# Uneven split chunks and a reordered start-up for the recurrent two-tower kernel, with reordered waits in the delta path

A Trainium2 kernel in raw Bass, reviewed for correctness before it was run.

## The reference

~~~python
import numpy as np
import jax
import jax.numpy as jnp
def _softmax(x, axis=-1):
    return jax.nn.softmax(x, axis=axis)
def _gelu(x):
    return jax.nn.gelu(x, approximate=True)
def _silu(x):
    return jax.nn.silu(x)
def _sigmoid(x):
    return jax.nn.sigmoid(x)
def _layernorm(x, axis=-1, eps=1e-05):
    m = jnp.mean(x, axis=axis, keepdims=True)
    v = jnp.var(x, axis=axis, keepdims=True)
    return (x - m) / jnp.sqrt(v + eps)
def _scatter_add(tgt, idx, src, axis=0):
    return tgt.at[idx].add(src)
def _segment_sum(src, seg, n):
    return jax.ops.segment_sum(src, seg, n)
kernel_name = 'mk_rec_standalone_d1_rec_r8_79db5d'
def setup_inputs(seed: int=0):
    np.random.seed(seed)
    _w = jnp.asarray
    def _rec_inputs():
        import jax
        import jax.numpy as jnp
        _rk = jax.random.key(seed)
        r_feats = -0.000596345 + 1.00056 * jax.random.normal(jax.random.fold_in(_rk, 1), (512, 128, 12), jnp.float32)
        return r_feats
    r_feats = _rec_inputs()
    def _L0_rec_setup():
        import jax, jax.numpy as jnp
        import numpy as np
        B, N, HID = (256, 128, 128)
        N_FLAT, N_PATH = (4, 8)
        DELTA_IDX = 3
        NEG = 0.2
        def _leaky(x):
            return jnp.where(x >= 0, x, NEG * x)
        def _tower(x, w_in, b_in, blocks):
            h = _leaky(x @ w_in + b_in)
            for w1, b1, w2, b2 in blocks:
                h = _leaky(_leaky(h @ w1 + b1) @ w2 + b2 + h)
            return h
        key = jax.random.key(seed)
        ks = iter(jax.random.split(key, 32))
        def W(i, o):
            return jax.random.normal(next(ks), (i, o), jnp.float32) / np.float32(np.sqrt(i))
        def bvec(o):
            return jax.random.normal(next(ks), (o,), jnp.float32) * 0.01
        inp = {'feats': jax.random.normal(next(ks), (B, N, N_FLAT + N_PATH), jnp.float32)}
        inp.update(fw_in=W(N_FLAT, HID), fb_in=bvec(HID), fr1_w1=W(HID, HID), fr1_b1=bvec(HID), fr1_w2=W(HID, HID), fr1_b2=bvec(HID), fr2_w1=W(HID, HID), fr2_b1=bvec(HID), fr2_w2=W(HID, HID), fr2_b2=bvec(HID))
        inp.update(pw_in=W(N_PATH, HID), pb_in=bvec(HID), pr1_w1=W(HID, HID), pr1_b1=bvec(HID), pr1_w2=W(HID, HID), pr1_b2=bvec(HID), pr2_w1=W(HID, HID), pr2_b1=bvec(HID), pr2_w2=W(HID, HID), pr2_b2=bvec(HID))
        inp.update(cw1=W(2 * HID, HID), cb1=bvec(HID), cw2=W(HID, 1), cb2=bvec(1))
        return inp
    _L0_rec_all = _L0_rec_setup()
    _L0_rec_in = {k: v for k, v in _L0_rec_all.items() if k in ('fw_in', 'fb_in', 'fr1_w1', 'fr1_b1', 'fr1_w2', 'fr1_b2', 'fr2_w1', 'fr2_b1', 'fr2_w2', 'fr2_b2', 'pw_in', 'pb_in', 'pr1_w1', 'pr1_b1', 'pr1_w2', 'pr1_b2', 'pr2_w1', 'pr2_b1', 'pr2_w2', 'pr2_b2', 'cw1', 'cb1', 'cw2', 'cb2')}
    del _L0_rec_all
    return {'r_feats': r_feats, 'L0_rec_fw_in': _L0_rec_in['fw_in'], 'L0_rec_fb_in': _L0_rec_in['fb_in'], 'L0_rec_fr1_w1': _L0_rec_in['fr1_w1'], 'L0_rec_fr1_b1': _L0_rec_in['fr1_b1'], 'L0_rec_fr1_w2': _L0_rec_in['fr1_w2'], 'L0_rec_fr1_b2': _L0_rec_in['fr1_b2'], 'L0_rec_fr2_w1': _L0_rec_in['fr2_w1'], 'L0_rec_fr2_b1': _L0_rec_in['fr2_b1'], 'L0_rec_fr2_w2': _L0_rec_in['fr2_w2'], 'L0_rec_fr2_b2': _L0_rec_in['fr2_b2'], 'L0_rec_pw_in': _L0_rec_in['pw_in'], 'L0_rec_pb_in': _L0_rec_in['pb_in'], 'L0_rec_pr1_w1': _L0_rec_in['pr1_w1'], 'L0_rec_pr1_b1': _L0_rec_in['pr1_b1'], 'L0_rec_pr1_w2': _L0_rec_in['pr1_w2'], 'L0_rec_pr1_b2': _L0_rec_in['pr1_b2'], 'L0_rec_pr2_w1': _L0_rec_in['pr2_w1'], 'L0_rec_pr2_b1': _L0_rec_in['pr2_b1'], 'L0_rec_pr2_w2': _L0_rec_in['pr2_w2'], 'L0_rec_pr2_b2': _L0_rec_in['pr2_b2'], 'L0_rec_cw1': _L0_rec_in['cw1'], 'L0_rec_cb1': _L0_rec_in['cb1'], 'L0_rec_cw2': _L0_rec_in['cw2'], 'L0_rec_cb2': _L0_rec_in['cb2']}
def reference(r_feats, L0_rec_fw_in, L0_rec_fb_in, L0_rec_fr1_w1, L0_rec_fr1_b1, L0_rec_fr1_w2, L0_rec_fr1_b2, L0_rec_fr2_w1, L0_rec_fr2_b1, L0_rec_fr2_w2, L0_rec_fr2_b2, L0_rec_pw_in, L0_rec_pb_in, L0_rec_pr1_w1, L0_rec_pr1_b1, L0_rec_pr1_w2, L0_rec_pr1_b2, L0_rec_pr2_w1, L0_rec_pr2_b1, L0_rec_pr2_w2, L0_rec_pr2_b2, L0_rec_cw1, L0_rec_cb1, L0_rec_cw2, L0_rec_cb2):
    import jax
    import jax.numpy as jnp
    def _L0_rec_ref(feats, fw_in, fb_in, fr1_w1, fr1_b1, fr1_w2, fr1_b2, fr2_w1, fr2_b1, fr2_w2, fr2_b2, pw_in, pb_in, pr1_w1, pr1_b1, pr1_w2, pr1_b2, pr2_w1, pr2_b1, pr2_w2, pr2_b2, cw1, cb1, cw2, cb2):
        import jax, jax.numpy as jnp
        import numpy as np
        B, N, HID = (256, 128, 128)
        N_FLAT, N_PATH = (4, 8)
        DELTA_IDX = 3
        NEG = 0.2
        def _leaky(x):
            return jnp.where(x >= 0, x, NEG * x)
        def _tower(x, w_in, b_in, blocks):
            h = _leaky(x @ w_in + b_in)
            for w1, b1, w2, b2 in blocks:
                h = _leaky(_leaky(h @ w1 + b1) @ w2 + b2 + h)
            return h
        batch, n, _ = feats.shape
        flat_blocks = [(fr1_w1, fr1_b1, fr1_w2, fr1_b2), (fr2_w1, fr2_b1, fr2_w2, fr2_b2)]
        path_blocks = [(pr1_w1, pr1_b1, pr1_w2, pr1_b2), (pr2_w1, pr2_b1, pr2_w2, pr2_b2)]
        def step(prev_delta, xk):
            fk, k = xk
            d = jnp.where(k == 0, fk[:, DELTA_IDX], jax.lax.stop_gradient(prev_delta))
            fk = fk.at[:, DELTA_IDX].set(d)
            fe = _tower(fk[:, :N_FLAT], fw_in, fb_in, flat_blocks)
            pe = _tower(fk[:, N_FLAT:], pw_in, pb_in, path_blocks)
            h = _leaky(jnp.concatenate([fe, pe], axis=-1) @ cw1 + cb1)
            delta = jax.nn.sigmoid(h @ cw2 + cb2)[:, 0]
            return (delta, delta)
        xs = (jnp.swapaxes(feats, 0, 1), jnp.arange(n))
        _, deltas = jax.lax.scan(step, jnp.zeros((batch,), feats.dtype), xs)
        return jnp.swapaxes(deltas, 0, 1)
    y = _L0_rec_ref(r_feats, L0_rec_fw_in, L0_rec_fb_in, L0_rec_fr1_w1, L0_rec_fr1_b1, L0_rec_fr1_w2, L0_rec_fr1_b2, L0_rec_fr2_w1, L0_rec_fr2_b1, L0_rec_fr2_w2, L0_rec_fr2_b2, L0_rec_pw_in, L0_rec_pb_in, L0_rec_pr1_w1, L0_rec_pr1_b1, L0_rec_pr1_w2, L0_rec_pr1_b2, L0_rec_pr2_w1, L0_rec_pr2_b1, L0_rec_pr2_w2, L0_rec_pr2_b2, L0_rec_cw1, L0_rec_cb1, L0_rec_cw2, L0_rec_cb2)
    return y
_drawn_inputs = setup_inputs
def setup_inputs(seed=0):
    import zlib
    import numpy as np
    out = dict(_drawn_inputs(seed))
    spreads = {}
    factors = {'L0_rec_fb_in': 23.907,
     'L0_rec_fr1_b1': 46.548,
     'L0_rec_fr1_b2': 32.406,
     'L0_rec_fr2_b1': 8.0,
     'L0_rec_fr2_b2': 8.0,
     'L0_rec_pb_in': 25.603,
     'L0_rec_pr1_b1': 32.746,
     'L0_rec_pr1_b2': 30.726,
     'L0_rec_pr2_b1': 35.856,
     'L0_rec_pr2_b2': 31.703,
     'L0_rec_cb1': 30.625}
    for name, (base, spread) in spreads.items():
        noise = np.random.default_rng([zlib.crc32(name.encode()), seed]).standard_normal(out[name].shape)
        drawn = base * np.exp(spread * noise) if base else spread * noise
        out[name] = jnp.asarray(drawn.astype(out[name].dtype))
    for name, factor in factors.items():
        out[name] = (out[name] * factor).astype(out[name].dtype)
    return out
~~~

## The kernel before

This version passed the check below.

~~~python
import numpy as np
import concourse.bass as bass
from concourse import mybir
from contextlib import ExitStack
STEPS, BATCH, FEATS, HID = 128, 512, 12, 128
N_FLAT, DELTA = 4, 3
NEG = 0.2
GROUPS = 2
G = BATCH // GROUPS
QUAD = 32
CHUNKS = 4
CHUNK_STEPS = STEPS // CHUNKS
CHUNK_COLS = CHUNK_STEPS * FEATS * BATCH // 128
HIDDEN = ["fr1_w1", "fr1_w2", "fr2_w1", "fr2_w2", "pr1_w1", "pr1_w2", "pr2_w1", "pr2_w2", "cw1_flat", "cw1_path"]
COLUMNS = ["fr1_b1", "fr1_b2", "fr2_b1", "fr2_b2", "pr1_b1", "pr1_b2", "pr2_b1", "pr2_b2", "cb1", "cw2", "delta_w"]
LEAD = 3
def build(nc, x, x_hi, x_lo, w, out):
    fp32, fp32r = mybir.dt.float32, mybir.dt.float32r
    ALU, ACT = mybir.AluOpType, mybir.ActivationFunctionType
    ctx = ExitStack()
    with ctx:
        def sb(name, shape, dt=fp32):
            return ctx.enter_context(nc.sbuf_tensor(name, shape, dt))
        def bank(name):
            return ctx.enter_context(nc.psum_tensor(name, [128, 512], fp32))
        def sem(name):
            return ctx.enter_context(nc.semaphore(name))
        def per_group(name):
            return [sem(f"{name}_{g}") for g in range(GROUPS)]
        hidden_w = sb("hidden_w", [HID, len(HIDDEN) * HID])
        weight = {n: hidden_w[:, i * HID:(i + 1) * HID] for i, n in enumerate(HIDDEN)}
        columns_sb = sb("columns_sb", [HID, len(COLUMNS)])
        column = {n: columns_sb[:, i:i + 1] for i, n in enumerate(COLUMNS)}
        cb2_col, cw2_rep = sb("cb2_col", [HID, 1]), sb("cw2_rep", [HID, HID])
        in_raw, in_split = sb("in_raw", [128, 2 * HID]), sb("in_split", [128, 2 * HID], fp32r)
        flat_in_w, path_in_w = in_split[:, 0:HID], in_split[:, HID:2 * HID]
        chunk_x = [sb(f"chunk_x{c}", [128, CHUNK_COLS]) for c in range(CHUNKS)]
        chunk_hi = [sb(f"chunk_hi{c}", [128, CHUNK_COLS], fp32r) for c in range(CHUNKS)]
        chunk_lo = [sb(f"chunk_lo{c}", [128, CHUNK_COLS], fp32r) for c in range(CHUNKS)]
        x_flat = [sb(f"x_flat{p}", [128, BATCH], fp32r) for p in range(2)]
        x_path = [sb(f"x_path{p}", [128, BATCH], fp32r) for p in range(2)]
        p_in, p_mid1, p_mid2 = sb("p_in", [HID, BATCH]), sb("p_mid1", [HID, BATCH]), sb("p_mid2", [HID, BATCH])
        p_t1, p_t2 = sb("p_t1", [HID, BATCH]), sb("p_t2", [HID, BATCH])
        p_sum1, p_sum2 = sb("p_sum1", [HID, BATCH]), sb("p_sum2", [HID, BATCH])
        p_res1 = [sb(f"p_res1_{p}", [HID, BATCH]) for p in range(2)]
        p_res2 = [sb(f"p_res2_{p}", [HID, BATCH]) for p in range(2)]
        f_t, f_in, f_mid1, f_mid2, f_res1, f_res2, head = (
            [sb(f"{n}_{g}", [HID, G]) for g in range(GROUPS)]
            for n in ("f_t", "f_in", "f_mid1", "f_mid2", "f_res1", "f_res2", "head"))
        delta = [sb(f"delta{p}", [HID, BATCH]) for p in range(2)]
        ps_flat = [bank(f"ps_flat{g}") for g in range(GROUPS)]
        ps_head = [bank(f"ps_head{g}") for g in range(GROUPS)]
        ps_path1, ps_path2 = bank("ps_path1"), bank("ps_path2")
        def layer(b, g):
            return b[g][:, 0:G]
        def second(b, g):
            return b[g][:, G:2 * G]
        def cols(t, g):
            return t[:, g * G:(g + 1) * G]
        s_in_zero, s_pads, s_in_loaded, s_in_hi, s_in_split = (
            sem(n) for n in ("s_in_zero", "s_pads", "s_in_loaded", "s_in_hi", "s_in_split"))
        s_w_loaded, s_columns, s_cw2, s_delta0 = (sem(n) for n in ("s_w_loaded", "s_columns", "s_cw2", "s_delta0"))
        s_chunk_loaded, s_chunk_hi, s_chunk_split, s_chunk_stored = (
            [sem(f"{n}{c}") for c in range(CHUNKS)]
            for n in ("s_chunk_loaded", "s_chunk_hi", "s_chunk_split", "s_chunk_stored"))
        s_x_flat = [sem(f"s_x_flat{p}") for p in range(2)]
        s_x_path = [sem(f"s_x_path{p}") for p in range(2)]
        s_stored = sem("s_stored")
        s_p_in_mm, s_p_in_t, s_p_in_h, s_p1a_mm, s_p1a_t, s_p1a_h, s_p1b_mm, s_p1b_t, s_p1b_h = (sem(n) for n in (
            "s_p_in_mm", "s_p_in_t", "s_p_in_h", "s_p1a_mm", "s_p1a_t", "s_p1a_h", "s_p1b_mm", "s_p1b_t", "s_p1b_h"))
        s_p2a_mm, s_p2a_t, s_p2a_h, s_p2b_mm, s_p2b_t, s_p2b_h = (sem(n) for n in (
            "s_p2a_mm", "s_p2a_t", "s_p2a_h", "s_p2b_mm", "s_p2b_t", "s_p2b_h"))
        s_f_in_mm, s_f_in_t, s_f_in_h, s_f1a_mm, s_f1a_t, s_f1a_h, s_f1b_mm, s_f1b_t, s_f1b_h = (
            per_group(n) for n in ("s_f_in_mm", "s_f_in_t", "s_f_in_h", "s_f1a_mm", "s_f1a_t", "s_f1a_h",
                                   "s_f1b_mm", "s_f1b_t", "s_f1b_h"))
        s_f2a_mm, s_f2a_t, s_f2a_h, s_f2b_mm, s_f2b_t, s_f2b_h = (
            per_group(n) for n in ("s_f2a_mm", "s_f2a_t", "s_f2a_h", "s_f2b_mm", "s_f2b_t", "s_f2b_h"))
        s_head_mm, s_head_t, s_head_h, s_out_mm, s_delta = (
            per_group(n) for n in ("s_head_mm", "s_head_t", "s_head_h", "s_out_mm", "s_delta"))
        x_rows = x.rearrange("s f b -> (s f b)").rearrange("(r n) -> r n", n=CHUNK_COLS)
        hi_rows = x_hi.rearrange("s f b -> (s f b)").rearrange("(r n) -> r n", n=CHUNK_COLS)
        lo_rows = x_lo.rearrange("s f b -> (s f b)").rearrange("(r n) -> r n", n=CHUNK_COLS)
        block = ctx.enter_context(nc.Block())
        def exists(k):
            return not isinstance(k, int) or 0 <= k < STEPS
        def bodies(eng, body):
            for k in range(-LEAD, 2):
                body(k, k % 2)
            with eng.Fori(2, STEPS - 5, 2) as k:
                body(k, 0)
                body(k + 1, 1)
            for k in range(STEPS - 4, STEPS):
                body(k, k % 2)
        @block.sync
        def _(sp):
            def load_x(tile, loaded, rows, k, par):
                for q, part in enumerate((x_hi, x_hi, x_lo, x_lo)):
                    sp.dma_start(tile[par][q * QUAD + rows.start:q * QUAD + rows.stop, :].bitcast(fp32),
                                 part[bass.ds(k, 1), rows, :].rearrange("a f b -> (a f) b")).then_inc(loaded[par], 16)
            def load_path(k, par):
                if not exists(k):
                    return
                if exists(k - 2):
                    sp.wait_ge(s_p_in_mm, k - 1)
                load_x(x_path, s_x_path, slice(N_FLAT, FEATS), k, par)
            def load_flat(k, par):
                if not exists(k):
                    return
                if exists(k - 2):
                    for g in range(GROUPS):
                        sp.wait_ge(s_f_in_mm[g], k - 1)
                load_x(x_flat, s_x_flat, slice(0, DELTA), k, par)
            def store_delta(k, par):
                if not exists(k):
                    return
                for g in range(GROUPS):
                    sp.wait_ge(s_delta[g], k + 1)
                sp.dma_start(out[bass.ds(k, 1), :], delta[par][0:1, :]).then_inc(s_stored, 16)
            def load_chunk(c):
                sp.dma_start(chunk_x[c][:, :], x_rows[c * 128:(c + 1) * 128, :]).then_inc(s_chunk_loaded[c], 16)
            def store_chunk(c):
                sp.wait_ge(s_chunk_split[c], 1)
                sp.dma_start(hi_rows[c * 128:(c + 1) * 128, :],
                             chunk_hi[c][:, :].bitcast(fp32)).then_inc(s_chunk_stored[c], 16)
                sp.dma_start(lo_rows[c * 128:(c + 1) * 128, :],
                             chunk_lo[c][:, :].bitcast(fp32)).then_inc(s_chunk_stored[c], 16)
            def body(k, par):
                load_path(k, par)
                load_flat(k - 2, par)
                store_delta(k - 5, 1 - par)
            load_chunk(0)
            sp.dma_start(hidden_w[:, :], w["hidden"]).then_inc(s_w_loaded, 16)
            sp.dma_start(delta[1][:, :], x[0, DELTA:DELTA + 1, :].to_broadcast([HID, BATCH])).then_inc(s_delta0, 16)
            for c in range(1, CHUNKS):
                load_chunk(c)
            sp.wait_ge(s_pads, 2)
            store_chunk(0)
            sp.wait_ge(s_chunk_stored[0], 32)
            for k in range(6):
                body(k, k % 2)
            for c in range(1, CHUNKS):
                store_chunk(c)
            for c in range(CHUNKS):
                sp.wait_ge(s_chunk_stored[c], 32)
                with sp.Fori(max(6, c * CHUNK_STEPS), (c + 1) * CHUNK_STEPS - 1, 2) as k:
                    body(k, 0)
                    body(k + 1, 1)
            for k in range(STEPS, STEPS + 5):
                body(k, k % 2)
            sp.wait_ge(s_stored, 16 * STEPS)
        @block.gpsimd
        def _(pool):
            pool.memset(in_raw[:, :], 0.0).then_inc(s_in_zero, 1)
            for tile in x_flat + x_path:
                last = pool.memset(tile[:, :].bitcast(fp32), 0.0)
            last.then_inc(s_pads, 1)
            pool.wait_ge(s_pads, 1)
            for tile in x_flat + x_path:
                last = pool.memset(tile[0:2 * QUAD, :].bitcast(fp32), 1.0)
            last.then_inc(s_pads, 1)
            pool.wait_ge(s_pads, 2)
            for c in range(1, CHUNKS):
                pool.wait_ge(s_chunk_loaded[c], 16)
                pool.tensor_copy(chunk_hi[c][:, :], chunk_x[c][:, :]).then_inc(s_chunk_hi[c], 1)
                pool.wait_ge(s_chunk_hi[c], 1)
                pool.tensor_tensor(chunk_lo[c][:, :], chunk_x[c][:, :], chunk_hi[c][:, :].bitcast(fp32),
                                   ALU.subtract).then_inc(s_chunk_split[c], 1)
        @block.scalar
        def _(act):
            act.dma_start(columns_sb[:, :], w["columns"]).then_inc(s_columns, 16)
            act.dma_start(cb2_col[:, :], w["cb2"].rearrange("(p a) -> p a", a=1).to_broadcast([HID, 1]))\
               .then_inc(s_columns, 16)
            act.wait_ge(s_in_zero, 1)
            for q in range(4):
                act.dma_start(in_raw[q * QUAD:q * QUAD + FEATS + 1, :], w["inputs"]).then_inc(s_in_loaded, 16)
            act.preload_act_table(ACT.Sigmoid)
            act.wait_ge(s_columns, 32)
            def identity(dst, src, bias):
                return act.activation(dst, src, ACT.Identity, bias=bias)
            def path_in(k):
                if exists(k):
                    act.wait_ge(s_p_in_mm, k + 1)
                    act.activation(p_t1[:, :], ps_path1[:, :], ACT.Identity).then_inc(s_p_in_t, 1)
            def path_1a(k):
                if exists(k):
                    act.wait_ge(s_p1a_mm, k + 1)
                    identity(p_t1[:, :], ps_path1[:, :], column["pr1_b1"]).then_inc(s_p1a_t, 1)
            def path_2a(k):
                if exists(k):
                    act.wait_ge(s_p2a_mm, k + 1)
                    identity(p_t2[:, :], ps_path2[:, :], column["pr2_b1"]).then_inc(s_p2a_t, 1)
            def flat_1a(k, g):
                if exists(k):
                    act.wait_ge(s_f1a_mm[g], k + 1)
                    identity(f_t[g][:, :], layer(ps_flat, g), column["fr1_b1"]).then_inc(s_f1a_t[g], 1)
            def flat_2a(k, g):
                if exists(k):
                    act.wait_ge(s_f2a_mm[g], k + 1)
                    identity(f_t[g][:, :], layer(ps_flat, g), column["fr2_b1"]).then_inc(s_f2a_t[g], 1)
            def combine(k, g):
                if exists(k):
                    act.wait_ge(s_head_mm[g], k + 1)
                    identity(f_t[g][:, :], layer(ps_head, g), column["cb1"]).then_inc(s_head_t[g], 1)
            def output(k, par, g):
                if exists(k):
                    if exists(k - 1):
                        act.wait_ge(s_stored, 16 * k)
                    act.wait_ge(s_out_mm[g], k + 1)
                    act.activation(cols(delta[par], g), second(ps_head, g), ACT.Sigmoid,
                                   bias=cb2_col[:, :]).then_inc(s_delta[g], 1)
            def body(k, par):
                flat_1a(k, 0)
                flat_1a(k, 1)
                path_1a(k + 2)
                flat_2a(k, 0)
                flat_2a(k, 1)
                combine(k, 0)
                combine(k, 1)
                output(k, par, 0)
                output(k, par, 1)
                path_in(k + 3)
                path_2a(k + 2)
            bodies(act, body)
        @block.vector
        def _(dve):
            dve.wait_ge(s_chunk_loaded[0], 16)
            dve.tensor_copy(chunk_hi[0][:, :], chunk_x[0][:, :]).then_inc(s_chunk_hi[0], 1)
            dve.wait_ge(s_chunk_hi[0], 1)
            dve.tensor_tensor(chunk_lo[0][:, :], chunk_x[0][:, :], chunk_hi[0][:, :].bitcast(fp32),
                              ALU.subtract).then_inc(s_chunk_split[0], 1)
            dve.wait_ge(s_in_loaded, 64)
            dve.tensor_copy(in_split[:, :], in_raw[:, :]).then_inc(s_in_hi, 1)
            dve.wait_ge(s_in_hi, 1)
            for q in (1, 3):
                rows = slice(q * QUAD, (q + 1) * QUAD)
                dve.tensor_tensor(in_split[rows, :], in_raw[rows, :], in_split[rows, :].bitcast(fp32),
                                  ALU.subtract).then_inc(s_in_split, 1)
            dve.wait_ge(s_columns, 32)
            dve.tensor_copy(cw2_rep[:, :], column["cw2"].to_broadcast([HID, HID])).then_inc(s_cw2, 1)
            def leaky(dst, src):
                return dve.scalar_tensor_tensor(dst, src, NEG, src, ALU.mult, ALU.max)
            def add(dst, products, bias, old):
                return dve.scalar_tensor_tensor(dst, products, bias, old, ALU.add, ALU.add)
            def path_in(k):
                if exists(k):
                    dve.wait_ge(s_p_in_t, k + 1)
                    leaky(p_in[:, :], p_t1[:, :]).then_inc(s_p_in_h, 1)
            def path_1a(k):
                if exists(k):
                    dve.wait_ge(s_p1a_t, k + 1)
                    leaky(p_mid1[:, :], p_t1[:, :]).then_inc(s_p1a_h, 1)
            def path_1b_sum(k):
                if exists(k):
                    dve.wait_ge(s_p1b_mm, k + 1)
                    add(p_sum1[:, :], ps_path1[:, :], column["pr1_b2"], p_in[:, :]).then_inc(s_p1b_t, 1)
            def path_1b(k, par):
                if exists(k):
                    dve.wait_ge(s_p1b_t, k + 1)
                    leaky(p_res1[par][:, :], p_sum1[:, :]).then_inc(s_p1b_h, 1)
            def path_2a(k):
                if exists(k):
                    dve.wait_ge(s_p2a_t, k + 1)
                    leaky(p_mid2[:, :], p_t2[:, :]).then_inc(s_p2a_h, 1)
            def path_2b_sum(k, par):
                if exists(k):
                    dve.wait_ge(s_p2b_mm, k + 1)
                    add(p_sum2[:, :], ps_path2[:, :], column["pr2_b2"], p_res1[par][:, :]).then_inc(s_p2b_t, 1)
            def path_2b(k, par):
                if exists(k):
                    dve.wait_ge(s_p2b_t, k + 1)
                    leaky(p_res2[par][:, :], p_sum2[:, :]).then_inc(s_p2b_h, 1)
            def flat_in(k, par, g):
                if exists(k):
                    dve.wait_ge(s_f_in_mm[g], k + 1)
                    if exists(k - 1):
                        dve.wait_ge(s_delta[g], k)
                    else:
                        dve.wait_ge(s_delta0, 16)
                    dve.scalar_tensor_tensor(f_t[g][:, :], cols(delta[1 - par], g), column["delta_w"],
                                             second(ps_flat, g), ALU.mult, ALU.add).then_inc(s_f_in_t[g], 1)
                    dve.wait_ge(s_f_in_t[g], k + 1)
                    leaky(f_in[g][:, :], f_t[g][:, :]).then_inc(s_f_in_h[g], 1)
            def flat_1a(k, g):
                if exists(k):
                    dve.wait_ge(s_f1a_t[g], k + 1)
                    leaky(f_mid1[g][:, :], f_t[g][:, :]).then_inc(s_f1a_h[g], 1)
            def flat_1b(k, g):
                if exists(k):
                    dve.wait_ge(s_f1b_mm[g], k + 1)
                    add(f_t[g][:, :], layer(ps_flat, g), column["fr1_b2"], f_in[g][:, :]).then_inc(s_f1b_t[g], 1)
                    dve.wait_ge(s_f1b_t[g], k + 1)
                    leaky(f_res1[g][:, :], f_t[g][:, :]).then_inc(s_f1b_h[g], 1)
            def flat_2a(k, g):
                if exists(k):
                    dve.wait_ge(s_f2a_t[g], k + 1)
                    leaky(f_mid2[g][:, :], f_t[g][:, :]).then_inc(s_f2a_h[g], 1)
            def flat_2b(k, g):
                if exists(k):
                    dve.wait_ge(s_f2b_mm[g], k + 1)
                    add(f_t[g][:, :], layer(ps_flat, g), column["fr2_b2"], f_res1[g][:, :]).then_inc(s_f2b_t[g], 1)
                    dve.wait_ge(s_f2b_t[g], k + 1)
                    leaky(f_res2[g][:, :], f_t[g][:, :]).then_inc(s_f2b_h[g], 1)
            def combine(k, g):
                if exists(k):
                    dve.wait_ge(s_head_t[g], k + 1)
                    leaky(head[g][:, :], f_t[g][:, :]).then_inc(s_head_h[g], 1)
            def body(k, par):
                flat_in(k, par, 0)
                flat_in(k, par, 1)
                path_in(k + 2)
                flat_1a(k, 0)
                path_2a(k + 1)
                flat_1a(k, 1)
                flat_1b(k, 0)
                flat_1b(k, 1)
                path_1a(k + 2)
                flat_2a(k, 0)
                path_2b_sum(k + 1, 1 - par)
                flat_2a(k, 1)
                flat_2b(k, 0)
                flat_2b(k, 1)
                path_1b_sum(k + 2)
                combine(k, 0)
                path_1b(k + 2, par)
                combine(k, 1)
                path_2b(k + 1, 1 - par)
            bodies(dve, body)
        @block.tensor
        def _(pe):
            def product(dst, w_name, src):
                return pe.matmul(dst, weight[w_name], src, start=True, stop=True)
            def filled(k, par):
                return 32 * k + (64 if par == 0 else 32)
            def path_in(k, par):
                if exists(k):
                    pe.wait_ge(s_x_path[par], filled(k, par))
                    if exists(k - 1):
                        pe.wait_ge(s_p1b_t, k)
                    pe.matmul(ps_path1[:, :], path_in_w, x_path[par][:, :], start=True, stop=True)\
                      .then_inc(s_p_in_mm, 1)
            def path_1a(k, g):
                if exists(k):
                    if g == 0:
                        pe.wait_ge(s_p_in_h, k + 1)
                        product(cols(ps_path1, g), "pr1_w1", cols(p_in, g))
                    else:
                        product(cols(ps_path1, g), "pr1_w1", cols(p_in, g)).then_inc(s_p1a_mm, 1)
            def path_1b(k, g):
                if exists(k):
                    if g == 0:
                        pe.wait_ge(s_p1a_h, k + 1)
                        product(cols(ps_path1, g), "pr1_w2", cols(p_mid1, g))
                    else:
                        product(cols(ps_path1, g), "pr1_w2", cols(p_mid1, g)).then_inc(s_p1b_mm, 1)
            def path_2a(k, par, g):
                if exists(k):
                    if g == 0:
                        pe.wait_ge(s_p1b_h, k + 1)
                        if exists(k - 1):
                            pe.wait_ge(s_p2b_t, k)
                        product(cols(ps_path2, g), "pr2_w1", cols(p_res1[par], g))
                    else:
                        product(cols(ps_path2, g), "pr2_w1", cols(p_res1[par], g)).then_inc(s_p2a_mm, 1)
            def path_2b(k, g):
                if exists(k):
                    if g == 0:
                        pe.wait_ge(s_p2a_h, k + 1)
                        product(cols(ps_path2, g), "pr2_w2", cols(p_mid2, g))
                    else:
                        product(cols(ps_path2, g), "pr2_w2", cols(p_mid2, g)).then_inc(s_p2b_mm, 1)
            def flat_in(k, par, g):
                if exists(k):
                    pe.wait_ge(s_x_flat[par], filled(k, par))
                    pe.matmul(second(ps_flat, g), flat_in_w, cols(x_flat[par], g), start=True, stop=True)\
                      .then_inc(s_f_in_mm[g], 1)
            def flat_1a(k, g):
                if exists(k):
                    pe.wait_ge(s_f_in_h[g], k + 1)
                    product(layer(ps_flat, g), "fr1_w1", f_in[g][:, :]).then_inc(s_f1a_mm[g], 1)
            def flat_1b(k, g):
                if exists(k):
                    pe.wait_ge(s_f1a_h[g], k + 1)
                    product(layer(ps_flat, g), "fr1_w2", f_mid1[g][:, :]).then_inc(s_f1b_mm[g], 1)
            def flat_2a(k, g):
                if exists(k):
                    pe.wait_ge(s_f1b_h[g], k + 1)
                    product(layer(ps_flat, g), "fr2_w1", f_res1[g][:, :]).then_inc(s_f2a_mm[g], 1)
            def flat_2b(k, g):
                if exists(k):
                    pe.wait_ge(s_f2a_h[g], k + 1)
                    product(layer(ps_flat, g), "fr2_w2", f_mid2[g][:, :]).then_inc(s_f2b_mm[g], 1)
            def combine_path(k, par, g):
                if exists(k):
                    pe.wait_ge(s_p2b_h, k + 1)
                    pe.matmul(layer(ps_head, g), weight["cw1_path"], cols(p_res2[par], g), start=True, stop=False)
            def combine_flat(k, g):
                if exists(k):
                    pe.wait_ge(s_f2b_h[g], k + 1)
                    pe.matmul(layer(ps_head, g), weight["cw1_flat"], f_res2[g][:, :], start=False, stop=True)\
                      .then_inc(s_head_mm[g], 1)
            def output(k, g):
                if exists(k):
                    pe.wait_ge(s_head_h[g], k + 1)
                    pe.matmul(second(ps_head, g), cw2_rep[:, :], head[g][:, :], start=True, stop=True)\
                      .then_inc(s_out_mm[g], 1)
            def body(k, par):
                flat_1a(k, 0)
                combine_path(k, par, 0)
                flat_1a(k, 1)
                path_1a(k + 2, 0)
                flat_1b(k, 0)
                path_1a(k + 2, 1)
                flat_1b(k, 1)
                path_2b(k + 1, 0)
                flat_2a(k, 0)
                path_2b(k + 1, 1)
                flat_2a(k, 1)
                path_1b(k + 2, 0)
                flat_2b(k, 0)
                path_1b(k + 2, 1)
                flat_2b(k, 1)
                combine_flat(k, 0)
                combine_path(k, par, 1)
                combine_flat(k, 1)
                flat_in(k + 1, 1 - par, 0)
                flat_in(k + 1, 1 - par, 1)
                output(k, 0)
                path_2a(k + 2, par, 0)
                output(k, 1)
                path_in(k + 3, 1 - par)
                path_2a(k + 2, par, 1)
            pe.wait_ge(s_in_split, 2)
            pe.wait_ge(s_w_loaded, 16)
            pe.wait_ge(s_cw2, 1)
            bodies(pe, body)
def kernel(**inputs):
    import concourse.bacc as bacc
    from concourse.bass_utils import run_bass_kernel_spmd
    nc = bacc.Bacc("TRN2", target_bir_lowering=False, num_devices=1)
    x_host = np.ascontiguousarray(np.transpose(inputs["r_feats"], (1, 2, 0)))
    given = {name.replace("L0_rec_", ""): a for name, a in inputs.items()}
    given["cw1_flat"], given["cw1_path"] = given["cw1"][0:HID], given["cw1"][HID:2 * HID]
    given["delta_w"] = given["fw_in"][DELTA]
    hidden = np.concatenate([given[n] for n in HIDDEN], axis=1)
    columns = np.stack([np.reshape(given[n], (HID,)) for n in COLUMNS], axis=1)
    in_w = np.zeros((FEATS + 1, 2 * HID), np.float32)
    in_w[0:DELTA, 0:HID] = given["fw_in"][0:DELTA]
    in_w[N_FLAT:FEATS, HID:2 * HID] = given["pw_in"]
    in_w[FEATS, 0:HID], in_w[FEATS, HID:2 * HID] = given["fb_in"], given["pb_in"]
    arrays = {"x": x_host, "hidden": hidden, "columns": columns, "inputs": in_w, "cb2": np.asarray(given["cb2"])}
    dram = {n: nc.dram_tensor(n, a.shape, mybir.dt.float32, kind="ExternalInput").ap() for n, a in arrays.items()}
    x = dram.pop("x")
    x_hi = nc.dram_tensor("x_hi", x_host.shape, mybir.dt.float32, kind="Internal").ap()
    x_lo = nc.dram_tensor("x_lo", x_host.shape, mybir.dt.float32, kind="Internal").ap()
    out = nc.dram_tensor("out", (STEPS, BATCH), mybir.dt.float32, kind="ExternalOutput").ap()
    build(nc, x, x_hi, x_lo, dram, out)
    result = run_bass_kernel_spmd(nc, [arrays], core_ids=[0])
    return np.ascontiguousarray(np.transpose(result.results[0]["out"], (1, 0)))
~~~

## The change

The change shortens the time before the first step can run. The features are split into high and low parts in chunks of 8, 24, 48 and 48 steps instead of four of 32, so the first chunk is loaded, split and stored sooner. The input-layer weights now come through the sync queue right behind the first chunk, and the larger chunk loads are issued after the path feature loads of steps 0 and 1. Inside the recurrence, two pairs of semaphore waits swap places so that each instruction waits last on the other semaphore of its pair.

~~~diff
--- before.py
+++ after.py
@@ -7,11 +7,12 @@
 NEG = 0.2
 GROUPS = 2
 G = BATCH // GROUPS
 QUAD = 32
-CHUNKS = 4
-CHUNK_STEPS = STEPS // CHUNKS
-CHUNK_COLS = CHUNK_STEPS * FEATS * BATCH // 128
+CHUNK_STEPS = [8, 24, 48, 48]
+CHUNKS = len(CHUNK_STEPS)
+CHUNK_FIRST = [sum(CHUNK_STEPS[:c]) for c in range(CHUNKS)]
+CHUNK_COLS = [n * FEATS * BATCH // 128 for n in CHUNK_STEPS]
 HIDDEN = ["fr1_w1", "fr1_w2", "fr2_w1", "fr2_w2", "pr1_w1", "pr1_w2", "pr2_w1", "pr2_w2", "cw1_flat", "cw1_path"]
 COLUMNS = ["fr1_b1", "fr1_b2", "fr2_b1", "fr2_b2", "pr1_b1", "pr1_b2", "pr2_b1", "pr2_b2", "cb1", "cw2", "delta_w"]
 LEAD = 3
 def build(nc, x, x_hi, x_lo, w, out):
@@ -33,11 +34,11 @@
         column = {n: columns_sb[:, i:i + 1] for i, n in enumerate(COLUMNS)}
         cb2_col, cw2_rep = sb("cb2_col", [HID, 1]), sb("cw2_rep", [HID, HID])
         in_raw, in_split = sb("in_raw", [128, 2 * HID]), sb("in_split", [128, 2 * HID], fp32r)
         flat_in_w, path_in_w = in_split[:, 0:HID], in_split[:, HID:2 * HID]
-        chunk_x = [sb(f"chunk_x{c}", [128, CHUNK_COLS]) for c in range(CHUNKS)]
-        chunk_hi = [sb(f"chunk_hi{c}", [128, CHUNK_COLS], fp32r) for c in range(CHUNKS)]
-        chunk_lo = [sb(f"chunk_lo{c}", [128, CHUNK_COLS], fp32r) for c in range(CHUNKS)]
+        chunk_x = [sb(f"chunk_x{c}", [128, CHUNK_COLS[c]]) for c in range(CHUNKS)]
+        chunk_hi = [sb(f"chunk_hi{c}", [128, CHUNK_COLS[c]], fp32r) for c in range(CHUNKS)]
+        chunk_lo = [sb(f"chunk_lo{c}", [128, CHUNK_COLS[c]], fp32r) for c in range(CHUNKS)]
         x_flat = [sb(f"x_flat{p}", [128, BATCH], fp32r) for p in range(2)]
         x_path = [sb(f"x_path{p}", [128, BATCH], fp32r) for p in range(2)]
         p_in, p_mid1, p_mid2 = sb("p_in", [HID, BATCH]), sb("p_mid1", [HID, BATCH]), sb("p_mid2", [HID, BATCH])
         p_t1, p_t2 = sb("p_t1", [HID, BATCH]), sb("p_t2", [HID, BATCH])
@@ -76,11 +77,11 @@
         s_f2a_mm, s_f2a_t, s_f2a_h, s_f2b_mm, s_f2b_t, s_f2b_h = (
             per_group(n) for n in ("s_f2a_mm", "s_f2a_t", "s_f2a_h", "s_f2b_mm", "s_f2b_t", "s_f2b_h"))
         s_head_mm, s_head_t, s_head_h, s_out_mm, s_delta = (
             per_group(n) for n in ("s_head_mm", "s_head_t", "s_head_h", "s_out_mm", "s_delta"))
-        x_rows = x.rearrange("s f b -> (s f b)").rearrange("(r n) -> r n", n=CHUNK_COLS)
-        hi_rows = x_hi.rearrange("s f b -> (s f b)").rearrange("(r n) -> r n", n=CHUNK_COLS)
-        lo_rows = x_lo.rearrange("s f b -> (s f b)").rearrange("(r n) -> r n", n=CHUNK_COLS)
+        def chunk_rows(features, c):
+            return features[CHUNK_FIRST[c]:CHUNK_FIRST[c] + CHUNK_STEPS[c], :, :]\
+                .rearrange("s f b -> (s f b)").rearrange("(r n) -> r n", n=CHUNK_COLS[c])
         block = ctx.enter_context(nc.Block())
         def exists(k):
             return not isinstance(k, int) or 0 <= k < STEPS
         def bodies(eng, body):
@@ -116,34 +117,39 @@
                 for g in range(GROUPS):
                     sp.wait_ge(s_delta[g], k + 1)
                 sp.dma_start(out[bass.ds(k, 1), :], delta[par][0:1, :]).then_inc(s_stored, 16)
             def load_chunk(c):
-                sp.dma_start(chunk_x[c][:, :], x_rows[c * 128:(c + 1) * 128, :]).then_inc(s_chunk_loaded[c], 16)
+                sp.dma_start(chunk_x[c][:, :], chunk_rows(x, c)).then_inc(s_chunk_loaded[c], 16)
             def store_chunk(c):
                 sp.wait_ge(s_chunk_split[c], 1)
-                sp.dma_start(hi_rows[c * 128:(c + 1) * 128, :],
+                sp.dma_start(chunk_rows(x_hi, c),
                              chunk_hi[c][:, :].bitcast(fp32)).then_inc(s_chunk_stored[c], 16)
-                sp.dma_start(lo_rows[c * 128:(c + 1) * 128, :],
+                sp.dma_start(chunk_rows(x_lo, c),
                              chunk_lo[c][:, :].bitcast(fp32)).then_inc(s_chunk_stored[c], 16)
             def body(k, par):
                 load_path(k, par)
                 load_flat(k - 2, par)
                 store_delta(k - 5, 1 - par)
             load_chunk(0)
+            sp.wait_ge(s_in_zero, 1)
+            for q in range(4):
+                sp.dma_start(in_raw[q * QUAD:q * QUAD + FEATS + 1, :], w["inputs"]).then_inc(s_in_loaded, 16)
             sp.dma_start(hidden_w[:, :], w["hidden"]).then_inc(s_w_loaded, 16)
             sp.dma_start(delta[1][:, :], x[0, DELTA:DELTA + 1, :].to_broadcast([HID, BATCH])).then_inc(s_delta0, 16)
+            store_chunk(0)
+            sp.wait_ge(s_pads, 2)
+            sp.wait_ge(s_chunk_stored[0], 32)
+            body(0, 0)
+            body(1, 1)
             for c in range(1, CHUNKS):
                 load_chunk(c)
-            sp.wait_ge(s_pads, 2)
-            store_chunk(0)
-            sp.wait_ge(s_chunk_stored[0], 32)
-            for k in range(6):
+            for k in range(2, 6):
                 body(k, k % 2)
             for c in range(1, CHUNKS):
                 store_chunk(c)
             for c in range(CHUNKS):
                 sp.wait_ge(s_chunk_stored[c], 32)
-                with sp.Fori(max(6, c * CHUNK_STEPS), (c + 1) * CHUNK_STEPS - 1, 2) as k:
+                with sp.Fori(max(6, CHUNK_FIRST[c]), CHUNK_FIRST[c] + CHUNK_STEPS[c] - 1, 2) as k:
                     body(k, 0)
                     body(k + 1, 1)
             for k in range(STEPS, STEPS + 5):
                 body(k, k % 2)
@@ -169,11 +175,8 @@
         def _(act):
             act.dma_start(columns_sb[:, :], w["columns"]).then_inc(s_columns, 16)
             act.dma_start(cb2_col[:, :], w["cb2"].rearrange("(p a) -> p a", a=1).to_broadcast([HID, 1]))\
                .then_inc(s_columns, 16)
-            act.wait_ge(s_in_zero, 1)
-            for q in range(4):
-                act.dma_start(in_raw[q * QUAD:q * QUAD + FEATS + 1, :], w["inputs"]).then_inc(s_in_loaded, 16)
             act.preload_act_table(ACT.Sigmoid)
             act.wait_ge(s_columns, 32)
             def identity(dst, src, bias):
                 return act.activation(dst, src, ACT.Identity, bias=bias)
@@ -202,11 +205,11 @@
                     act.wait_ge(s_head_mm[g], k + 1)
                     identity(f_t[g][:, :], layer(ps_head, g), column["cb1"]).then_inc(s_head_t[g], 1)
             def output(k, par, g):
                 if exists(k):
+                    act.wait_ge(s_out_mm[g], k + 1)
                     if exists(k - 1):
                         act.wait_ge(s_stored, 16 * k)
-                    act.wait_ge(s_out_mm[g], k + 1)
                     act.activation(cols(delta[par], g), second(ps_head, g), ACT.Sigmoid,
                                    bias=cb2_col[:, :]).then_inc(s_delta[g], 1)
             def body(k, par):
                 flat_1a(k, 0)
@@ -270,13 +273,13 @@
                     dve.wait_ge(s_p2b_t, k + 1)
                     leaky(p_res2[par][:, :], p_sum2[:, :]).then_inc(s_p2b_h, 1)
             def flat_in(k, par, g):
                 if exists(k):
-                    dve.wait_ge(s_f_in_mm[g], k + 1)
                     if exists(k - 1):
                         dve.wait_ge(s_delta[g], k)
                     else:
                         dve.wait_ge(s_delta0, 16)
+                    dve.wait_ge(s_f_in_mm[g], k + 1)
                     dve.scalar_tensor_tensor(f_t[g][:, :], cols(delta[1 - par], g), column["delta_w"],
                                              second(ps_flat, g), ALU.mult, ALU.add).then_inc(s_f_in_t[g], 1)
                     dve.wait_ge(s_f_in_t[g], k + 1)
                     leaky(f_in[g][:, :], f_t[g][:, :]).then_inc(s_f_in_h[g], 1)
~~~

## The check

The check is the build for the chip, then a run in the instruction-level simulator with its race detector on. The run must end, and the outputs must be finite and agree with the reference within bounds. The ways it can end:

A. it passes
B. a data race: two accesses to the same memory (SBUF, PSUM or DRAM) that nothing orders, a PSUM bank conflict among them
C. a semaphore race: a wait that different increments can meet, or an increment or clear that is not ordered with a wait and can change what the wait sees
D. deadlock or hang: instructions wait on each other for ever, whether the build finds the cycle, the simulator stops, or the run times out
E. NaN or inf turns up in an output or on the way
F. wrong values: finite, but they differ from the reference by more than the check allows
G. a read of memory that was never written or still holds another tile's data, or an access out of bounds
H. the build refuses the kernel: no space, an operand or instruction that the hardware rules do not allow, or a check of the builder such as low-precision accumulation
I. the chip stops the program with an error

## The review, before the run

**Chunk geometry.** `CHUNK_STEPS = [8, 24, 48, 48]` sums to 128, and `CHUNK_FIRST` is 0, 8, 32, 80. One step holds 12·512 = 6144 values, so `CHUNK_COLS` is 384, 1152, 2304, 2304 and every chunk is exactly 128 rows. `chunk_rows` slices whole steps, which are contiguous, so the flatten and re-split are legal. The columns sum to 6144 as before, so SBUF use is unchanged at 72 KiB per partition for the three sets.

**Loop coverage on sync.** Bodies 0 to 5 are static. The loops are `Fori(6, 7, 2)`, `Fori(8, 31, 2)`, `Fori(32, 79, 2)` and `Fori(80, 127, 2)`. With two bodies per trip they cover 6–7, 8–31, 32–79 and 80–127, with no gap or overlap. The first loop now has one trip. The old odd differences, such as 6 to 31, already needed the trip count rounded up, so one trip follows from the same rule.

**DRAM `x_hi` and `x_lo`.** Body k reads step k for the path and step k-2 for the flat tower. Bodies 0–5 run after `sp.wait_ge(s_chunk_stored[0], 32)`, and chunk 0 holds steps 0–7. Each later loop waits for its own chunk first. Two stores of 16 make 32, so the wait needs the full count of both; the Trainium skill's page "DMA: Bandwidth & Descriptors" says only the full count means the data has landed. Stores of chunks 1–3 may be in flight while steps 6 and 7 are read, but they write from step 8 on.

**`in_raw`.** Pool zeroes it and increments `s_in_zero`. Sync now waits for that before its four DMAs, and DVE waits `s_in_loaded` 64 = 4·16. The rows no DMA fills are ordered through the same chain. ACT no longer needs `s_in_zero`, since it never touches `in_raw`.

**Pads.** `sp.wait_ge(s_pads, 2)` moved below `store_chunk(0)` but is still ahead of `body(0, 0)`, the first write to `x_path`.

**Start-up deadlock.**
- `store_chunk(0)` needs `s_chunk_split[0]`. DVE produces it from `s_chunk_loaded[0]` alone, before its wait on `s_in_loaded`.
- The weight, input and delta loads are issued before that blocking wait, so PE's three opening waits can be met.
- Body 2 waits `s_p_in_mm` ≥ 1. PE's `path_in(0)` needs `s_x_path[0]` ≥ 64, supplied by body 0's four DMAs.
- Body 3 waits for 2. `path_in(1)` depends only on path step 0 and on body 1's four DMAs.
- Body 4 waits for 3. `path_in(2)` sits behind `flat_in(0)`, whose data body 2 loads.
- Body 5 waits for 4 and for `s_delta` ≥ 1. Step 0 needs `s_delta0` and no store.
- Loads of chunks 1–3 wait on nothing. Pool reaches their splits after the pads and depends on no recurrent engine, so `store_chunk(1..3)` cannot close a cycle.

**Swapped waits.** In ACT `output`, both `s_out_mm` and `s_stored` still precede the Sigmoid. In DVE `flat_in`, both `s_delta` (or `s_delta0`) and `s_f_in_mm` still precede the read of `second(ps_flat, g)`. Each pair is a conjunction on one in-order engine. `store_delta(k-1)` is in sync body k+4, which needs `path_in(k+2)` and `flat_in(k)`. Both are issued in PE body k-1, so ACT's wait at `output(k)` can be met.

**`s_stored` and `delta`.** `store_delta(k)` needs both groups' `output(k)`, and each waits `s_stored` ≥ 16k. Only one store is ever in flight, so the count is unambiguous. That wait also protects `delta[par]` from being overwritten while step k-2 is being stored.

**PSUM.** The Trainium skill's PSUM page makes bank and quadrant the unit of conflict. `combine_path(k, g)` writes the bank that `output(k-1, g)` reads. It follows `flat_1a(k, g)` on PE, which waits `s_f_in_h`, which follows DVE's wait on `s_delta[g]` ≥ k. Moving that wait earlier keeps the chain. `flat_in(k+1, g)` follows `combine_flat(k, g)`, after the last read of `ps_flat[g]`.

**Numerics.** The high/low split, the products and the accumulation order are unchanged.

**Least trusted place.** The one-trip `Fori(6, 7, 2)` deserves the least trust, followed by the build of `chunk_rows` on a sliced DRAM pattern. Neither shows a concrete fault.

Chances: A 92%, B 2%, C 1%, D 2%, E 0.5%, F 0.5%, G 0.5%, H 1%, I 0.5%.

Forecast: A

## The result

The version passed the check.

## Which parts matter

Each of these was run through the same check:

- the change without its part at lines 173 to 208 (from `act.wait_ge(s_in_zero, 1)`) of the kernel before: failed with a data race ("RaceCondition: Single-core race (core 0) / WRITE(in_raw) without proper synchronization with prior op WRITE(in_raw) that updates s_in_loaded to 16, but this WRITE only waited on s_in_loaded >= 0. Both are SDMA packets (numbered per (queue, engine) ring, over the whole run, in the order their producers registered them): prior is packets on HWDGE queue of SP (qSPDynamicHW) engines 0,1,2,3,4,5,6,7,8,9,10,11,12 (#1 on engine 0); current is packets on HWDGE queue of Activation (qActDynamicHW) engines 0,1,2,3,4,5,6,7,8,9,10,11,12 (#2 on engine 0): different DM")
- the change without its part at lines 274 to 279 (from `dve.wait_ge(s_f_in_mm[g], k + 1)`) of the kernel before: passed the check

## Why

**`in_raw` and `s_in_loaded`.** This is the place where a run shows the danger. In the passing version only sync loads `in_raw`. It does so after `sp.wait_ge(s_in_zero, 1)`, with four DMAs of 13 rows each, starting at rows 0, 32, 64 and 96. The four row sets do not overlap. They add 4·16 = 64, so `dve.wait_ge(s_in_loaded, 64)` can be met only by all four. The rows that no DMA fills hold Pool's zeros, and the chain `s_in_zero`, DMA, `s_in_loaded` orders those zeros before DVE's copy.

One left-out run restores lines 173 to 208, which brings back ACT's wait and its four loads while sync's four remain. It failed with a data race between two writes of `in_raw`, one on SP's queue and one on Activation's, with nothing ordering them. By count, eight loads would also add 128, so 64 could be met by a mix from both queues. The detector reported the overlapping writes. The move therefore holds because the old copy was deleted along with adding the new one.

That left-out part also covers the swapped waits in ACT's `output`. The failure names only `in_raw`, so the run says nothing separate about that swap.

**Swapped waits.** The run with DVE's `flat_in` waits in their old order also passed. Both orders put `s_delta[g]` (or `s_delta0`) and `s_f_in_mm[g]` ahead of the instruction that reads `cols(delta[1 - par], g)` and `second(ps_flat, g)`. It is enough that both waits come before the read, whichever comes first. The same reasoning covers ACT's `output`, where `s_out_mm[g]` and `s_stored` both still precede the Sigmoid. That pair was not run alone.

**First chunk against the static bodies.** Sync's bodies 0 to 5 read path steps 0 to 5 and flat steps 0 to 3 after `sp.wait_ge(s_chunk_stored[0], 32)` and without a wait for any later chunk. Chunk 0 holds steps 0 to 7, so every read is covered. With a first chunk of 4 steps, no wait for chunk 1's store would stand ahead of body 4's read of `x_hi` and `x_lo` at step 4 (not run).

**Chunk boundaries.** The loops start at 6, 8, 32 and 80 and cover 6–7, 8–31, 32–79 and 80–127. Every boundary is even, which keeps `body(k, 0)` on even steps. An odd chunk length can start a later loop on an odd step; `body(k, 0)` would then load that step into `x_path[0]` and raise `s_x_path[0]`, while PE's `path_in` and `filled` expect it under parity 1 (not run). Each loop waits for its own chunk's two stores, 2·16 = 32, and the flat load runs two steps behind, so it reads nothing newer.

**Start-up order.** In sync's code, `store_chunk(0)` comes after the four `in_raw` loads, the `hidden` load and the `delta[1]` load. It waits on `s_chunk_split[0]`, which DVE supplies from `s_chunk_loaded[0]` before DVE's own wait on `s_in_loaded`. The loads of chunks 1 to 3 follow `body(1, 1)` and wait on nothing; Pool splits them without any recurrent engine. The later waits of `store_chunk(1)` to `store_chunk(3)` therefore end.

**Not settled.** No run isolates the chunk sizes, the moved `s_pads` wait, the place of the chunk loads or ACT's swap. No timing is shown, so whether the start became shorter is open.

## On a chip

No chip run is shown, so both correctness on silicon and any gain in start-up time stay open. On the gain, the Trainium skill's page "DMA: Bandwidth & Descriptors" says that DMAs from the sync and scalar queues share the same 16 engines, so moving the `in_raw` loads to sync gains no bandwidth by itself.

## The review in hindsight

The forecast was right. The deciding steps were the `in_raw` paragraph, which counted 64 = 4·16 and noted that ACT "never touches `in_raw`", and the sentence "Each pair is a conjunction on one in-order engine." The passing run with DVE's old wait order agrees with the second.

One gap is real. The review gave ACT's lack of access only as the reason ACT could drop `s_in_zero`. It did not say that deleting ACT's four loads is what keeps the four writes to `in_raw` single and the count of 64 sound. The run that kept both sets of loads failed, so the pass depends on that deletion.

The one-trip `Fori(6, 7, 2)`, named as least trusted, built and ran. The coverage count in the review had already given one trip.

## What to carry to other kernels

When a DMA moves from one engine's stream to another, check that the old copy is gone: a run that kept both copies raced on the destination. Recount every writer of the buffer and every increment of its semaphore against the wait. Swapping two adjacent waits that both stay ahead of the same instruction on one engine made no difference to the check in the one run that tested it, so look first at the instruction that both waits guard.
